# A change to a kernel

A Trainium2 kernel in raw Bass. Each change is traced through the code before it is run; then its result is given, and at the end why.

## The inputs

From the reference program:

~~~python
kernel_name = 'mk_cond_resid_d4_seqx_r4_29bfe0'
~~~

The reference program's inputs, by name, type and shape:

~~~text
x: float32 [64, 64, 256]
cond_1024: float32 [64, 256]
L0_cond_Wq: float32 [256, 256]
L0_cond_bq: float32 [256]
L0_cond_Wk_is: float32 [256, 256]
L0_cond_bk_is: float32 [256]
L0_cond_Wv_is: float32 [256, 256]
L0_cond_bv_is: float32 [256]
L0_cond_Wg: float32 [256, 1024]
L0_cond_bg: float32 [1024]
L0_cond_Wk_cs: float32 [256, 256]
L0_cond_bk_cs: float32 [256]
L0_cond_Wv_cs: float32 [256, 256]
L0_cond_bv_cs: float32 [256]
L0_cond_Wo_is: float32 [256, 256]
L0_cond_bo_is: float32 [256]
L0_cond_Wo_cs: float32 [256, 256]
L0_cond_bo_cs: float32 [256]
L0_cond_Wgate: float32 [512, 256]
L0_cond_bgate: float32 [256]
L0_cond_W1: float32 [256, 1024]
L0_cond_b1: float32 [1024]
L0_cond_W2: float32 [1024, 256]
L0_cond_b2: float32 [256]
L0_cond_ln1_g: float32 [256]
L0_cond_ln1_b: float32 [256]
L0_cond_ln2_g: float32 [256]
L0_cond_ln2_b: float32 [256]
L0_cond_Wout: float32 [256, 256]
L0_cond_bout: float32 [256]
L1_cond_Wx: float32 [256, 256]
L1_cond_Wh: float32 [256, 256]
L1_cond_b: float32 [256]
L2_cond_Wx: float32 [256, 1024]
L2_cond_Wh: float32 [256, 1024]
L2_cond_b: float32 [1024]
L3_cond_conv_b: float32 [256]
L3_cond_Wp: float32 [256, 128]
L3_cond_bp: float32 [128]
L3_cond_Ws: float32 [256, 64]
L3_cond_bs: float32 [64]
L3_cond_A_log: float32 [64]
L3_cond_dt_log: float32 [64]
L3_cond_Wo: float32 [64, 256]
L3_cond_bo: float32 [256]
~~~

## The kernel

This version passes the check below. Parts that the changes do not touch are left out, as marked.

~~~python
from contextlib import ExitStack
import concourse.bass as bass
from concourse import mybir
ALU = mybir.AluOpType
ACT = mybir.ActivationFunctionType
AX = mybir.AxisListType
F32 = mybir.dt.float32
BF16 = mybir.dt.bfloat16
P = 128
B, T, D = 64, 64, 256
H, DH, NK = 16, 16, 4
KT = D // P
HG = P // DH
CB = 8
CN = CB * T
NCH = B // CB
PAIRS = CB // 2
# ... lines 18 to 23 left out
def cond_resid_kernel(nc, a, out):
    ctx = ExitStack()
    with ctx:
        def sem(name):
            return ctx.enter_context(nc.semaphore(name))
        arena = ctx.enter_context(nc.sbuf_tensor("arena", [P, 52800], F32))
        psum = ctx.enter_context(nc.psum_tensor("psum", [P, 8, 512], F32))
        taken = [0]
        def carve(*dims):
            n = 1
            for d in dims:
                n *= d
            v = arena[:, taken[0]:taken[0] + n]
            taken[0] += n
            assert taken[0] <= 52800, taken[0]
            names = "abcd"[:len(dims)]
            if len(dims) == 1:
                return v
            return v.rearrange(f"p ({' '.join(names)}) -> p {' '.join(names)}",
                               **{n: d for n, d in zip(names, dims)})
        ident = carve(P)
        xT_all = carve(KT, T, B)
        phase_start = taken[0]
        overlay = phase_start + (T + B) * D
        wq, wk, wv = carve(KT, D), carve(KT, D), carve(KT, D)
        w_is = carve(KT, 2 * D)
        w_cs = carve(KT, 2 * D)
# ... lines 51 to 59 left out
        kcsT = carve(KT, B, NK)
        kcs_bd = carve(KT, HG, CB * NK)
        vcs_rep = carve(PAIRS, D)
        vcs_bd = carve(PAIRS, D)
        v_bd = carve(CB, H // 2, 2, DH)
        e = carve(2 * 512)
        pT = carve(2 * PAIRS, P)
        contexts = carve(2 * KT, CN)
# ... lines 68 to 75 left out
        ffT = carve(KT, CN)
        hT = carve(FT, CN)
        xres = carve(KT, CN)
# ... lines 79 to 81 left out
        assert taken[0] <= overlay
        taken[0] = overlay
        zT, qT, kT = carve(KT, CN), carve(KT, CN), carve(KT, CN)
        k_bd = carve(KT, HG, CN)
# ... lines 86 to 91 left out
        condT = z_nat[:, 0, 0:KT * B].rearrange("p (k n) -> p k n", k=KT)
        gtT = z_nat[:, 1:3, :].rearrange("p a b -> p (a b)").rearrange("p (j k b) -> p j k b", j=NK, k=KT)
        vcs_nat = lnb[0:B]
        mask_f = x1_res[:, 1, 0:T]
        c_is, c_cs = cols[:, 32:34], cols[:, 34:36]
# ... lines 97 to 104 stand in the diff
        def col(name, k):
            c = COL[name] + k
# ... lines 107 to 197 left out
        def count(value):
            return max(value, 0) if isinstance(value, int) else value
        def apart(eng):
            eng.sem_inc(passed, 1)
        def diag_rows(h):
            return slice(h * DH, (h + 1) * DH)
        kp = "(k p) n -> p k n"
        loads = []
        loads.append((wq, a["L0_cond_Wq"].rearrange(kp, p=P)))
        loads.append((wk, a["L0_cond_Wk_is"].rearrange(kp, p=P)))
        loads.append((wv, a["L0_cond_Wv_is"].rearrange(kp, p=P)))
        loads.append((zT, a["xT"].rearrange(kp, p=P)[:, :, 0:CN]))
        loads.append((cols[:, 0:NCOLS], a["cols0"]))
        first_loads, loads = loads, []
        loads.append((condT, a["condT"].rearrange(kp, p=P)))
        loads.append((wg, a["L0_cond_Wg"].rearrange(kp, p=P)))
        loads.append((bgc, a["bg_cols"]))
        loads.append((wvcs, a["L0_cond_Wv_cs"].rearrange(kp, p=P)))
        loads.append((wkcs, a["L0_cond_Wk_cs"].rearrange(kp, p=P)))
        loads.append((mask_f, a["mask"]))
        loads.append((hmask, a["hmask"]))
        loads.append((ident, a["ident"]))
        loads.append((vmask, a["vmask"]))
        cond_loads, loads = loads, []
        loads.append((w_is[:, :, 0:D], a["L0_cond_Wo_is"].rearrange(kp, p=P)))
        loads.append((w_cs[:, :, 0:D], a["L0_cond_Wo_cs"].rearrange(kp, p=P)))
        loads.append((wog_is, a["Wo_isT"].rearrange(kp, p=P)))
        loads.append((wog_cs, a["Wo_csT"].rearrange(kp, p=P)))
        loads.append((wgate, a["L0_cond_Wgate"].rearrange(kp, p=P)))
        gate_loads, loads = loads, []
        loads.append((w1, a["L0_cond_W1"].rearrange(kp, p=P)))
        loads.append((w2, a["L0_cond_W2"].rearrange(kp, p=P)))
        loads.append((wout, a["L0_cond_Wout"].rearrange(kp, p=P)))
        loads.append((ln1_g_row, a["L0_cond_ln1_g"].partition_broadcast(P)))
        loads.append((x1_b_row, a["L0_cond_ln1_b"].partition_broadcast(P)))
        loads.append((x1_res[:, 0, :], a["L0_cond_b2"].partition_broadcast(P)))
        loads.append((bias3[:, 2 * D:3 * D], a["L0_cond_bgate"].partition_broadcast(P)))
        LD_W = 16 * len(loads)
        LD_GATE = 16 * len(gate_loads)
# ... lines 237 to 255 stand in the diff
        cc, fc, ig, tc, h2n = carve(P), carve(P), carve(P), carve(P), carve(P)
        brow = carve(5 * D)
        bparts = carve(5 * D // 2).bitcast(BF16)
        bpart = carve(5 * D // 2).bitcast(BF16)
        ones = carve(B // 2).bitcast(BF16)
# ... lines 261 to 273 stand in the diff
        bpart_done = sem("bpart_done")
        brest_done = sem("brest_done")
# ... lines 276 to 288 left out
        tc_done = sem("tc_done")
        h2_done = sem("h2_done")
# ... lines 291 to 302 stand in the diff
        cvt_ps = sem("cvt_ps")
        cvt_done = sem("cvt_done")
# ... lines 305 to 311 left out
        v_done = sem("v_done")
        col3 = sem("col3")
# ... lines 314 to 330 stand in the diff
                step(t, t % 2)
            with eng.Fori(2, T // 2 - 1) as i:
# ... lines 333 to 338 left out
        def since(t, begin):
            return not isinstance(t, int) or t >= begin
        def sp_tail(sp):
            def load(landed, dst, src):
                sp.dma_start(dst, src).then_inc(landed, 16)
            sp.wait_ge(pv_ps, PAIRS * NCH)
            load(ld_bias, brow[:, 0:D], a["L1_cond_b"].partition_broadcast(P))
            load(ld_bias, brow[:, D:5 * D], a["L2_cond_b"].partition_broadcast(P))
            load(ld2, wx1, a["L1_cond_Wx"].rearrange(kp, p=P))
            load(ld2, wh1, a["L1_cond_Wh"].rearrange(kp, p=P))
            load(ld2, h1T, a["condT"].rearrange(kp, p=P))
            load(ld2, h2T, a["condT"].rearrange(kp, p=P))
            for k in range(KT):
# ... lines 352 to 394 stand in the diff
                return [psum[64 * h:64 * h + 64, bank, 0:n] for h in range(2)]
            def l1_x(t, r):
                pe.wait_ge(x1s_done, t + 1)
                pe.wait_ge(h1_done, count(t - 1))
                for h, o in enumerate(halves(r, P)):
                    mm(o, ones, bparts[:, h * P:(h + 1) * P], start=True, stop=False)
                for k in range(KT):
                    for h, o in enumerate(halves(r, P)):
                        mm(o, x1s[r][:, k, :], wx1[:, k, h * P:(h + 1) * P], start=False, stop=False)
            def l1_h(t, r):
                pe.wait_ge(h1t_done, t)
                for k in range(KT):
                    for h, o in enumerate(halves(r, P)):
                        x = mm(o, h1T[:, k, :], wh1[:, k, h * P:(h + 1) * P], start=False, stop=k == 1)
                x.then_inc(a1_ps, 1)
            def l2_part(r, k, src, w):
                for h in range(2):
                    x = mm(psum[64 * h:64 * h + 64, 2 + r, :], src[:, k, :], w[:, k, :, h * P:(h + 1) * P],
                           start=False, stop=w is wh2 and k == 1)
                return x
            def l2_bias(t, r):
                pe.wait_ge(x2_done, t + 1)
                pe.wait_ge(g_done, count(t - 1))
                bp = bparts[:, D:5 * D].rearrange("p (g n) -> p g n", g=4)
                for h in range(2):
                    mm(psum[64 * h:64 * h + 64, 2 + r, :], ones, bp[:, :, h * P:(h + 1) * P], start=True, stop=False)
# ... lines 421 to 424 left out
            def turn_h1(t):
# ... lines 426 to 428 left out
                pe.transpose(psum[:, 4, 0:P], h1n, ident).then_inc(h1t_ps, 1)
            def turn_h2(t):
                pe.wait_ge(h2_done, t + 1)
# ... lines 432 to 451 stand in the diff
                if before(t, T - 1):
                    turn_h1(t + 1)
                if before(t, T):
                    l2_part(r, 1, x2s[r], wx2)
                if since(t, 1):
# ... lines 457 to 462 stand in the diff
            l1_x(0, 0)
            l1_h(0, 0)
# ... lines 465 to 472 stand in the diff
                for k in range(KT):
                    for h in range(2):
# ... lines 475 to 502 stand in the diff
                    n = 4 * j + g
                    h, i = g // 2, g % 2
                    pe.wait_ge(cvt_done, count(2 * (n - 1)))
                    for b in range(4):
                        q = h * 32 + j * CB + i * 4 + b
                        x = pe.transpose(psum[:, n % 2, b * P:(b + 1) * P], conv[:, :, q], ident)
# ... lines 509 to 511 left out
                if j > 1:
                    out_rows(4 * (j - 2) + 3)
# ... lines 514 to 520 stand in the diff
                            x = mm(psum[64 * h:64 * h + 64, 6 + w, :], wp[:, k, w * NS:(w + 1) * NS],
                                   cvT[h][:, k, :], start=k == 0, stop=k == 1)
# ... lines 523 to 525 left out
        def dve_tail(dve):
            tt = dve.tensor_tensor
            def cell(t):
# ... lines 529 to 531 left out
                tt(fc, ifo[:, 1, :], cc, ALU.mult).then_inc(fc_done, 1)
                dve.wait_ge(g_done, t + 1)
                tt(ig, ifo[:, 0, :], gg, ALU.mult).then_inc(ig_done, 1)
                dve.wait_ge(fc_done, t + 1)
                dve.wait_ge(ig_done, t + 1)
                tt(cc, fc, ig, ALU.add).then_inc(c_done, 1)
# ... lines 538 to 542 left out
            def layer1_out(t, r):
                dve.wait_ge(a2_ps, count(t - 1))
                dve.wait_ge(x3_done, count(t - 1))
                dve.wait_ge(x1s_done, t + 1)
                tt(x2s[r], h1T_ps, x1s[r], ALU.add).then_inc(x2_done, 1)
            def hidden(t, r):
                dve.wait_ge(tc_done, t + 1)
                dve.wait_ge(h2t_ps, t)
                tt(h2n, ifo[:, 2, :], tc, ALU.mult).then_inc(h2_done, 1)
                dve.wait_ge(h2t_ps, t + 1)
# ... lines 553 to 559 stand in the diff
            def step(t, r):
                if since(t, 1):
                    cell(t - 1)
                if before(t, T - 1):
                    copy_h1(t + 1)
                if since(t, 1):
# ... lines 566 to 575 stand in the diff
                                  ).then_inc(u_done, 1)
            dve.wait_ge(col3, 1)
            dve.scalar_tensor_tensor(out=cols3[:, 9:11], in0=cols3[:, 3:5], scalar=0.0, in1=cols3[:, 7:9],
                                     op0=ALU.max, op1=ALU.add).then_inc(col3, 1)
            dve.wait_ge(col3, 2)
            tt(cols3[:, 11:12], cols3[:, 9:10], cols3[:, 10:11], ALU.mult).then_inc(col3, 1)
            dve.wait_ge(col3, 3)
            dve.tensor_scalar(cols3[:, 12:13], cols3[:, 11:12], -1.0, 1.0, ALU.mult, ALU.add
                              ).then_inc(col3, 1)
            dve.wait_ge(u_ps, 4)
            dd = decay_data.rearrange("p (b t) -> p b t", t=T)
            dve.memset(dd, 1.0).then_inc(col3, 1)
            dve.wait_ge(col3, 5)
# ... lines 589 to 597 stand in the diff
                dve.wait_ge(ln_done, j + 1)
                dve.scalar_tensor_tensor(out=bt[:, r, :], in0=bt[:, r, :], scalar=0.0, in1=soft[:, r, :], op0=ALU.max,
                                         op1=ALU.add).then_inc(sp_done, 1)
            def drive(j):
                dve.wait_ge(sp_done, j + 1)
                dve.scalar_tensor_tensor(out=u[:, j, :], in0=u[:, j, :], scalar=cols3[:, 10:11], in1=bt[:, j % 2, :],
                                         op0=ALU.mult, op1=ALU.mult).then_inc(v_done, 1)
            def scan(j):
                dve.wait_ge(v_done, j + 1)
                dve.wait_ge(col3, 7)
                dve.wait_ge(yy_done, count(j - 1))
                dve.tensor_tensor_scan(st3[:, j % 2, :], decay_data, u[:, j, :], 0.0, ALU.mult, ALU.add
                                       ).then_inc(scan_done, 1)
            def read_out(j):
                dve.wait_ge(scan_done, j + 1)
# ... lines 613 to 663 stand in the diff
                a2 = psum[:, 2 + r, :].rearrange("p (g n) -> p g n", g=4)
                act.wait_ge(a2_ps, t + 1)
                act.wait_ge(h2_done, t)
                ac(ifo, a2[:, 0:3], ACT.Sigmoid).then_inc(ifo_done, 1)
                ac(gg, a2[:, 3], ACT.Tanh).then_inc(g_done, 1)
            def layer1(t, r):
                act.wait_ge(a1_ps, t + 1)
                act.wait_ge(h1t_ps, t)
                ac(h1n, psum[:, r, 0:P], ACT.Tanh).then_inc(h1_done, 1)
# ... lines 673 to 683 stand in the diff
                if before(t, T - 1):
# ... lines 685 to 707 stand in the diff
                act.wait_ge(sp_done, count(j - 1))
                log_part(soft[:, r, :], bt[:, r, :], j + 1).then_inc(ln_done, 1)
# ... lines 710 to 715 stand in the diff
                pool.wait_ge(a1_ps, count(t - 1))
                apart(pool)
                pool.tensor_copy(x1s[r], xT_all[:, :, bass.ds(t, 1), :].rearrange("p k o b -> p k (o b)")
                                 ).then_inc(x1s_done, 1)
            def keep(t, r):
                pool.wait_ge(x3_done, t + 1)
                apart(pool)
                pool.tensor_copy(xT_all[:, :, bass.ds(t, 1), :].rearrange("p k o b -> p k (o b)"), x3s[r]
                                 ).then_inc(x3all_done, 1)
            pool.wait_ge(xout_done, KT * NCH)
            for t in range(4):
                stage(t, t % 2)
            keep(0, 0)
            with pool.Fori(2, T // 2) as i:
                stage(2 * i, 0)
                keep(2 * i - 3, 1)
                stage(2 * i + 1, 1)
# ... lines 733 to 743 stand in the diff
            step(0, None, 1)
            step(1, 0, 2)
            with eng.Fori(2, NCH - 1) as c:
# ... lines 747 to 750 left out
        def _(sp):
            def load(landed, dst, src):
                sp.dma_start(dst, src).then_inc(landed, 16)
            def load_zt(n):
                sp.wait_ge(v_ps, 2 * n)
                apart(sp)
                load(ld_zt, zT, a["xT"].rearrange(kp, p=P)[:, :, bass.ds(n * CN, CN)])
            def load_vcs(c):
                apart(sp)
                src = vcs_dram.rearrange("j (i s) n -> s j i n", s=2)[:, :, bass.ds(c * PAIRS, PAIRS), :]
                for half in range(2):
                    for j in range(NK):
                        sp.dma_start(vcs_rep[64 * half + j:64 * half + 64:NK],
                                     src[half, j].unsqueeze(0).broadcast_to([H, PAIRS, D])).then_inc(ld_vcs, 16)
            def spread_k(c):
                sp.wait_ge(zero_done, 1)
                apart(sp)
                sp.wait_ge(kt_done, KT * (c + 1))
                apart(sp)
                sp.wait_ge(scores_ps, PAIRS * c)
                for h in range(HG):
                    sp.dma_start(k_bd[diag_rows(h), :, h, :], kT[diag_rows(h)]).then_inc(ld_kbd, 16)
# ... lines 773 to 779 left out
            sp.wait_ge(vcs_done, NK)
            sp.dma_start(vcs_dram.rearrange("j b n -> b j n"), vcs_nat).then_inc(st_vcs, 16)
            sp.wait_ge(st_vcs, 16)
# ... lines 783 to 786 left out
            def step(c, q, n):
                if n is not None and since(n, 2):
                    load_zt(n)
                if q is not None:
                    sp.wait_ge(iz_done, PAIRS * q)
                    apart(sp)
                    load(ld_zn, z_nat, a["x_nat"].rearrange("(c i p) n -> c p i n", i=PAIRS, p=P)[q])
                    sp.wait_ge(xout_done, KT * q)
                    apart(sp)
                    load(ld_xr, xres, a["xT"].rearrange(kp, p=P)[:, :, bass.ds(q * CN, CN)])
                if n is not None:
                    sp.wait_ge(vcsbd_done, n)
# ... lines 799 to 803 left out
        def _(pe):
            mm = pe.matmul
# ... lines 806 to 839 left out
            def bias_rows():
# ... lines 841 to 843 left out
                for i, c_ in enumerate((c_is, c_cs)):
                    for k in range(KT):
                        x = mm(psum[:, 7, i * D + k * P:i * D + (k + 1) * P], c_[:, k:k + 1].broadcast_to([P, P]),
                               ident, start=True, stop=True)
# ... lines 848 to 903 left out
            def transposes(c, p):
# ... lines 905 to 910 left out
                pe.transpose(cspT_ps, cs_e.rearrange("p a b -> p (a b)"), ident).then_inc(pt_ps, 1)
# ... lines 912 to 929 left out
            def project(q, i, nq):
# ... lines 931 to 937 left out
                if i >= 2:
                    pe.wait_ge(abias_done, count(PAIRS * q + i - 1))
                bank = 4 + 2 * (i % 2)
# ... lines 941 to 957 left out
            def ff_up(q, i):
# ... lines 959 to 963 left out
                if i >= 4:
                    pe.wait_ge(gelu_done, count(FT * q + i - 3))
# ... lines 966 to 1059 left out
        def layer_norm(dve, q, ks):
# ... lines 1061 to 1066 left out
            dve.tensor_scalar(ve, mv[:, :, 1], EPS, None, ALU.add).then_inc(ves, 1)
# ... lines 1068 to 1072 left out
        def _(dve):
            tt, ts = dve.tensor_tensor, dve.tensor_scalar
            def setup():
                dve.wait_ge(ld_cond, LD_COND)
                dve.tensor_copy(mask_l[:], ident[:, 0:T]).then_inc(mask_done, 1)
                dve.tensor_copy(mask_r[:], mask_f).then_inc(mask_done, 1)
                dve.wait_ge(gt_ps, 1)
                tt(gtT.rearrange("p j k b -> p (j k) b"), psum[:, 6, :].rearrange("p (a b) -> p a b", b=B),
                   bgc.unsqueeze(2).broadcast_to([P, NK * KT, B]), ALU.add).then_inc(gt_done, 1)
# ... lines 1082 to 1086 left out
                for g in range(KT):
                    ts(kcsT[:, g].rearrange("p b j -> p j b"),
                       psum[:, 7, g * 256:(g + 1) * 256].rearrange("p (j b) -> p j b", b=B),
                       col("bk_cs", g), None, ALU.add).then_inc(kcs_done, 1)
            def gate_weights():
# ... lines 1092 to 1096 left out
                tt(c_is, psum[:, 6, 0:2], cols[:, COL["bo_is"]:COL["bo_is"] + 2], ALU.add).then_inc(cst_done, 1)
                tt(c_cs, psum[:, 6, 2:4], cols[:, COL["bo_cs"]:COL["bo_cs"] + 2], ALU.add).then_inc(cst_done, 1)
            def bias_rows():
                dve.wait_ge(ld_w, LD_W)
                tt(x1_b_row, x1_b_row, x1_res[:, 0, :], ALU.add).then_inc(half_done, 1)
# ... lines 1102 to 1106 left out
            def qkv(n):
                dve.wait_ge(scores_ps, PAIRS * n)
                for g in range(KT):
                    dve.wait_ge(kq_ps, 4 * n + 3 + g)
                    ts(qT[:, g, :], psum[:, 6 + g, :], col("bq", g), None, ALU.add).then_inc(qt_done, 1)
# ... lines 1112 to 1124 left out
            def shift(c, p):
                u = PAIRS * c + p + 1
                dve.wait_ge(nmax_done, u)
                dve.wait_ge(pt_ps, count(u - 1))
                tt(e3, s3, nmax.unsqueeze(2).broadcast_to([P, H, T]), ALU.subtract).then_inc(sub_done, 1)
                dve.wait_ge(csmax_done, u)
                tt(cs_e, cs3, csm.unsqueeze(2).broadcast_to([P, H, NK]), ALU.subtract).then_inc(cssub_done, 1)
            def sums(c, p):
                u = PAIRS * c + p + 1
                dve.wait_ge(exp_done, u)
                dve.tensor_reduce(rsum, e3, AX.X, ALU.add).then_inc(rsum_done, 1)
                dve.wait_ge(csexp_done, u)
                dve.tensor_reduce(css, cs_e, AX.X, ALU.add).then_inc(cssum_done, 1)
# ... lines 1138 to 1140 left out
                tt(e3, e3, rinv.unsqueeze(2).broadcast_to([P, H, T]), ALU.mult).then_inc(p_done, 1)
# ... lines 1142 to 1144 left out
                tt(cs_e, cs_e, css.unsqueeze(2).broadcast_to([P, H, NK]), ALU.mult).then_inc(csp_done, 1)
# ... lines 1146 to 1149 left out
            def add_bias(q, i):
                dve.wait_ge(a_ps, PAIRS * q + i + 1)
                dve.wait_ge(f_done, count(PAIRS * q + i - 1))
                banks = psum[:, 4 + 2 * (i % 2):6 + 2 * (i % 2), :].rearrange("p a n -> p (a n)")
                tt(proj3[:, i % 2], banks[:, 0:3 * D], bias3, ALU.add).then_inc(abias_done, 1)
            def fuse(q, i):
# ... lines 1156 to 1159 left out
                dve.scalar_tensor_tensor(out=x3[:, 1], in0=x3[:, 2], scalar=1.0, in1=x3[:, 1], op0=ALU.add,
# ... lines 1161 to 1165 left out
                dve.scalar_tensor_tensor(out=lnb[:, i, :], in0=x3[:, 1], scalar=0.5, in1=x3[:, 0], op0=ALU.mult,
                                         op1=ALU.add).then_inc(f_done, 1)
            def copy_xT(q, turned, bank, dst, g, b, copied):
                for k in range(KT):
                    dve.wait_ge(turned, KT * q + k + 1)
                    ts(dst[:, k, :], psum[:, bank + k, :], col(g, k), col(b, k), ALU.mult, ALU.add
                       ).then_inc(copied, 1)
            def add_ff(q, i):
# ... lines 1174 to 1177 left out
                tt(lnb[:, i, :], psum[:, 4 + i, 0:D], x1_res[:, i, :], ALU.add).then_inc(y_done, 1)
            def residual(q):
                dve.wait_ge(ld_xr, 16 * (q + 1))
                for m in range(KT):
                    dve.wait_ge(wout_ps, KT * q + m + 1)
                    dve.scalar_tensor_tensor(
                        out=xT_all[:, m, :, bass.ds(q * CB, CB)].rearrange("p t b -> p b t"),
                        in0=psum[:, 6 + m, :].rearrange("p (b t) -> p b t", t=T), scalar=col("bout", m),
                        in1=xres[:, m, :].rearrange("p (b t) -> p b t", t=T), op0=ALU.add,
                        op1=ALU.add).then_inc(xout_done, 1)
            def split_biases():
                dve.wait_ge(ld_bias, 32)
                dve.wait_ge(bones, 3)
                for i in range(3):
                    row = slice(32 * i, 32 * i + 1)
                    dve.wait_ge(brest_done, i)
                    dve.tensor_copy(bparts[row], brow[row]).then_inc(bpart_done, 1)
                    if i < 2:
                        dve.tensor_copy(bpart, brow).then_inc(bpart_done, 1)
                        dve.wait_ge(bpart_done, 2 * i + 2)
                        tt(brow, brow, bpart, ALU.subtract).then_inc(brest_done, 1)
            def step(c, q, n):
                for p in range(PAIRS):
# ... lines 1201 to 1209 left out
                    if p == 1 and q is not None and since(q, 1):
# ... lines 1211 to 1267 left out
        def _(act):
            ac = act.activation
            def keys(n):
                act.wait_ge(ld_kbd, 16 * HG * n)
                for g in range(KT):
                    act.wait_ge(kq_ps, 4 * n + g + 1)
                    ac(kT[:, g, :], psum[:, 4 + g, :], ACT.Identity, bias=col("bk_is", g)).then_inc(kt_done, 1)
            def values(n):
                act.wait_ge(pv_ps, PAIRS * n)
                act.wait_ge(v_ps, 2 * n + 1)
                for half in range(2):
                    for h2 in range(2):
                        dst, src = values_of(0, half, h2)
                        ac(dst, src, ACT.Copy).then_inc(v0_done, 1)
            def exps(c, p):
                u = PAIRS * c + p + 1
                act.wait_ge(sub_done, u)
                ac(e, e, ACT.Exp, scale=SCALE).then_inc(exp_done, 1)
                act.wait_ge(cssub_done, u)
                ac(cs_e, cs_e, ACT.Exp, scale=SCALE).then_inc(csexp_done, 1)
            def copies(c, p):
                u = PAIRS * c + p + 1
                act.wait_ge(pt_ps, u)
                act.wait_ge(pv_ps, count(u - 1))
                ac(pT[:, 4:8, :], pT_ps[:, 4:8, :], ACT.Copy).then_inc(pt1_done, 1)
                if p == 0 and isinstance(c, int) and c == 0:
                    act.wait_ge(zero_done, 2)
                for half in range(2):
                    d = slice(half * 64, half * 64 + 64)
                    ac(cs_pT[d, d], cspT_ps[:, d], ACT.Copy).then_inc(cspt_done, 1)
            def copy_contexts(c, p):
# ... lines 1299 to 1301 left out
                ac(contexts[:, :, p * P:(p + 1) * P], contexts_ps, ACT.Copy).then_inc(ctx_done, 1)
            def gate(q, i):
                act.wait_ge(abias_done, PAIRS * q + i + 1)
                g = proj3[:, i % 2, 2 * D:3 * D]
                ac(g, g, ACT.Tanh, scale=0.5).then_inc(th_done, 1)
# ... lines 1307 to 1353 left out
        def _(pool):
            tt = pool.tensor_tensor
# ... lines 1356 to 1379 left out
            def mix(q, i):
# ... lines 1381 to 1383 left out
                tt(x3[:, 1], x3[:, 1], x3[:, 0], ALU.subtract).then_inc(dd_done, 1)
# ... lines 1385 to 1387 left out
                tt(x3[:, 0], x3[:, 0], z_nat[:, i, :], ALU.add).then_inc(iz_done, 1)
            def tail(q, p):
                if p == 0:
# ... lines 1391 to 1393 left out
                    tt(rstd, ve, neg_half, ALU.pow).then_inc(rstd1, 1)
# ... lines 1395 to 1404 left out
                if p == 3:
                    pool.wait_ge(ve2, q + 1)
                    tt(rstd, ve, neg_half, ALU.pow).then_inc(rstd2, 1)
# ... lines 1408 to 1454 left out
~~~

## The check

Each version is built for the chip and then run in the instruction-level simulator with its race detector on. The run must end, and the outputs must be finite and agree with the reference within bounds. A version can fail by a data race, a semaphore race, a deadlock, NaN or inf, wrong values, a read of memory that it has not written, or a refusal by the build. The simulator fills memory that was never written with NaN and refuses most reads of bytes that still belong to an earlier tile. The race detector takes semaphore waits and drains, with what follows from them, as order. Queue order serves between TensorE's matmuls and transposes, except in the row-tile case below; on another engine it does not order a compute instruction's write after an earlier compute instruction's read, whatever the distance. It also counts as data races, when nothing orders them, two engines on one PSUM bank and 32-partition quadrant, reads included; two matmuls from different row tiles of one tiling mode into one bank and quadrant; and two Pool instructions in which different Q7 cores both read or both write the same 16 partitions, the cores being counted from each operand's start partition. A wait on an engine's compute instruction covers its earlier compute instructions. Most reads of SBUF or PSUM bytes last written under another tensor's name are refused, padding included.

## Change 1, to the kernel above

~~~diff
--- before.py
+++ after.py
@@ -97,8 +97,7 @@
         mask_l = ctx.enter_context(nc.sbuf_tensor("mask_l", [P, T], BF16))
         mask_r = ctx.enter_context(nc.sbuf_tensor("mask_r", [P, T], BF16))
         vcs_dram = nc.dram_tensor("vcs_dram", (NK, B, D), F32, kind="Internal").ap()
-        x3_dram = nc.dram_tensor("x3_dram", (T, B, D), F32, kind="Internal").ap()
-        x3r_dram = nc.dram_tensor("x3r_dram", (T, B, D), F32, kind="Internal").ap()
+        taps_dram = nc.dram_tensor("taps_dram", (D, P), F32, kind="Internal").ap()
         COL = {name: 2 * i for i, name in enumerate(COLS0)}
         NCOLS = 2 * (len(COLS0) - 1) + FT
         bgc = proj3[:, 0, 0:8]
@@ -237,19 +236,23 @@
         LD_FIRST = 16 * len(first_loads)
         LD_COND = 16 * len(cond_loads)
         taken[0] = phase_start
-        toeplitz = carve(T, D)
-        x3r = carve(B, D)
-        assert taken[0] == overlay
+        toeplitz = carve(P, T)
+        x3r = carve(P, B)
+        cp_rows, cp_cols = carve(D), carve(KT, P)
+        decay_data = carve(CN)
+        cvT = carve(KT, CN), carve(KT, CN)
+        bt, ct, soft, st3, y3 = (carve(2, CN) for _ in range(5))
+        out_rows_sb = carve(16, 2, D)
+        assert taken[0] <= overlay
+        taken[0] = overlay
         ws, wp, wo3 = carve(KT, NS), carve(KT, 2 * NS), carve(D)
-        cols3 = carve(16)
+        cols3 = carve(18)
         buffers = taken[0]
         wx1, wh1 = carve(KT, D), carve(KT, D)
         wx2, wh2 = carve(KT, 4, D), carve(KT, 4, D)
         x1s = [carve(KT, B), carve(KT, B)]
         x2s = [carve(KT, B), carve(KT, B)]
-        x3pair = carve(KT, 2, B)
-        x3s = [x3pair[:, :, r, :] for r in range(2)]
-        x3n = carve(D)
+        x3s = [carve(KT, B), carve(KT, B)]
         h1T, h2T = carve(KT, B), carve(KT, B)
         h1n = carve(P)
         ifo, gg = carve(3, P), carve(P)
@@ -261,13 +264,6 @@
         taken[0] = buffers
         conv = carve(P, B)
         u = carve(4, CN)
-        taken[0] = P
-        decay_data = carve(CN)
-        cvT = carve(KT, CN), carve(KT, CN)
-        bt, ct, soft, st3, y3 = (carve(2, CN) for _ in range(5))
-        taken[0] = phase_start + T * D
-        x3t = carve(B // 2, D)
-        bo_row = carve(D)
         ld2 = sem("ld2")
         ld_toe = sem("ld_toe")
         bones = sem("bones")
@@ -291,12 +287,12 @@
         h2t_ps = sem("h2t_ps")
         h2t_done = sem("h2t_done")
         x3_done = sem("x3_done")
-        x3_ps = sem("x3_ps")
-        x3n_done = sem("x3n_done")
+        ld_cp = sem("ld_cp")
+        cp_ps = sem("cp_ps")
+        cp_done = sem("cp_done")
+        st_cp = sem("st_cp")
         x3all_done = sem("x3all_done")
         ld3 = sem("ld3")
-        ld_x3r = sem("ld_x3r")
-        ld_x3t = sem("ld_x3t")
         u_ps = sem("u_ps")
         u_done = sem("u_done")
         conv_ps = sem("conv_ps")
@@ -314,17 +310,13 @@
         scan_done = sem("scan_done")
         yy_done = sem("yy_done")
         yo_ps = sem("yo_ps")
-        xb_done = sem("xb_done")
-        o_done = sem("o_done")
+        bo_done = sem("bo_done")
+        o_done = [sem(f"o_done_{r}") for r in range(2)]
         st_out = sem("st_out")
-        st_x3 = sem("st_x3")
         st_x3r = sem("st_x3r")
         conv_done = [sem(f"conv_done_{r}") for r in range(2)]
         LD2 = 16 * 8
-        LATE = 3 * T // 4
-        def tiles(g):
-            j, h = g // 2, g % 2
-            return slice(16 * h + 4 * j, 16 * h + 4 * j + 4)
+        LD3 = 16 * 11
         STEPS = T
         def wave(eng, step):
             for t in range(4):
@@ -352,43 +344,37 @@
                 load(ld2, wx2[:, k], a["L2_cond_Wx"].rearrange("(k p) (g n) -> k p g n", p=P, n=D)[k])
                 load(ld2, wh2[:, k], a["L2_cond_Wh"].rearrange("(k p) (g n) -> k p g n", p=P, n=D)[k])
             load(ld3, ws, a["L3_cond_Ws"].rearrange(kp, p=P))
-            load(ld3, wp, a["L3_cond_Wp"].rearrange(kp, p=P))
+            for r in range(2):
+                load(ld3, wp[64 * r:64 * r + 64],
+                     a["L3_cond_Wp"].rearrange("(r c p) n -> r p c n", r=2, p=64)[r])
             for h in range(2):
                 load(ld3, wo3[64 * h:64 * h + 64], a["L3_cond_Wo"])
-            load(ld3, cols3[:, 0:7], a["cols3"])
+            load(ld3, cols3[:, 0:5], a["cols3"][:, 0:5])
+            for r in range(2):
+                for c in range(2):
+                    sp.dma_start(cols3[64 * r:64 * r + 64, 5 + c:6 + c], a["cols3"][64 * c:64 * c + 64, 5 + r:6 + r],
+                                 allow_slow_non_contiguous=True).then_inc(ld3, 16)
+            sp.dma_start(cols3[:, 13:15], a["L3_cond_bo"].rearrange("(k p) -> p k", p=P),
+                         allow_slow_non_contiguous=True).then_inc(ld3, 16)
             sp.wait_ge(xout_done, KT * NCH)
-            cp = a["cond_pad"]
-            load(ld_toe, toeplitz[0:T].rearrange("p t d -> p (t d)"),
-                 bass.AP(cp.tensor, D, [[D, T], [1, T * D]]))
-            def store(t):
-                sp.wait_ge(x3n_done, t + 1)
-                apart(sp)
-                sp.dma_start(x3_dram[bass.ds(t - 1, 2)].rearrange("o b n -> (o b) n"), x3n).then_inc(st_x3, 16)
-                for r in range(2):
-                    sp.dma_start(x3r_dram[bass.ds(T - t - r, 1)].rearrange("o b n -> (o b) n"),
-                                 x3n[B * r:B * (r + 1)]).then_inc(st_x3r, 16)
-            store(1)
-            with sp.Fori(1, LATE // 2) as i:
-                store(2 * i + 1)
-            sp.wait_ge(st_x3r, 16 * LATE)
-            load(ld_x3r, x3r[T - LATE:T], x3r_dram[T - LATE:T])
-            with sp.Fori(LATE // 2, T // 2) as i:
-                store(2 * i + 1)
-            sp.wait_ge(st_x3, 8 * T)
-            sp.wait_ge(st_x3r, 16 * T)
-            load(ld_x3r, x3r[0:T - LATE], x3r_dram[0:T - LATE])
-            sp.wait_ge(conv_ps, 16)
-            x3_tiles = x3_dram.rearrange("t (i s) n -> s t i n", s=2)
-            load(ld_x3t, bo_row, a["L3_cond_bo"].partition_broadcast(P))
-            for g in range(8):
-                for h in range(2):
-                    load(ld_x3t, x3t[T * h:T * h + T, 4 * g:4 * g + 4, :], x3_tiles[h][:, tiles(g), :])
-            out_tiles = out.rearrange("(i h) t n -> (h t) i n", h=2)
-            for g in range(8):
-                sp.wait_ge(o_done, 2 * (g + 1))
-                sp.dma_start(out_tiles[:, tiles(g), :], x3t[:, 4 * g:4 * g + 4, :]
-                             ).then_inc(st_out, 16)
-            sp.wait_ge(st_out, 16 * 8)
+            load(ld_cp, cp_rows, a["cond_pad"])
+            sp.wait_ge(cp_done, 1)
+            sp.dma_start(taps_dram.rearrange("(k p) j -> p k j", p=P), cp_cols).then_inc(st_cp, 16)
+            sp.wait_ge(st_cp, 16)
+            for r in range(2):
+                load(ld_toe, toeplitz[64 * r:64 * r + 64],
+                     bass.AP(taps_dram.tensor, r * P * P + 1, [[1, T], [P, P], [1, T]]))
+            for t in range(T):
+                sp.wait_ge(x3_done, t + 1)
+                for k in range(KT):
+                    row = 64 * k + T - 1 - t
+                    sp.dma_start(x3r[row:row + 1], x3s[t % 2][:, k, :]).then_inc(st_x3r, 16)
+            out_tiles = out.rearrange("b t n -> (b t) n").rearrange("(m q p) n -> m p q n", q=2, p=P)
+            for m in range(16):
+                j, h, i = m // 4, m // 2 % 2, m % 2
+                sp.wait_ge(o_done[m % 2], m // 2 + 1)
+                sp.dma_start(out_tiles[8 * h + 2 * j + i], out_rows_sb[:, m]).then_inc(st_out, 16)
+            sp.wait_ge(st_out, 16 * 16)
         def pe_tail(pe):
             mm = pe.matmul
             def halves(bank, n):
@@ -432,20 +418,11 @@
                 pe.wait_ge(h2t_done, t)
                 pe.wait_ge(x3_done, t)
                 pe.transpose(psum[:, 5, 0:P], h2n, ident).then_inc(h2t_ps, 1)
-            def turn_x3(t):
-                pe.wait_ge(x3_done, t + 1)
-                pe.wait_ge(x3n_done, t - 1)
-                apart(pe)
-                for k in range(KT):
-                    x = pe.transpose(psum[:, 6, k * P:(k + 1) * P], x3pair[:, k].rearrange("p r b -> p (r b)"), ident)
-                x.then_inc(x3_ps, 2)
             def step(t, r):
                 if since(t, 1):
                     l2_h(t - 1, 1 - r)
                 if before(t, T - 1):
                     l1_h(t + 1, 1 - r)
-                if since(t, 2) and r == 1:
-                    turn_x3(t - 2)
                 if before(t, T):
                     l2_bias(t, r)
                     l2_part(r, 0, x2s[r], wx2)
@@ -457,6 +434,10 @@
                     turn_h2(t - 1)
                 if before(t, T - 2):
                     l1_x(t + 2, r)
+            pe.wait_ge(ld_cp, 16)
+            for k in range(KT):
+                x = pe.transpose(psum[:, 6, k * P:(k + 1) * P], cp_rows[:, k * P:(k + 1) * P], ident)
+            x.then_inc(cp_ps, 1)
             pe.wait_ge(ld2, LD2)
             pe.wait_ge(bones, 3)
             pe.wait_ge(bpart_done, 5)
@@ -465,8 +446,7 @@
             l1_x(1, 1)
             turn_h1(0)
             wave(pe, step)
-            turn_x3(T - 1)
-            pe.wait_ge(ld3, 16 * 5)
+            pe.wait_ge(ld3, LD3)
             pe.wait_ge(x3all_done, T)
             for j in range(4):
                 pe.wait_ge(u_done, count(j - 1))
@@ -475,28 +455,39 @@
                         rhs = xT_all[:, k, :, h * 32 + j * CB:h * 32 + (j + 1) * CB].rearrange("p t b -> p b t")
                         x = mm(psum[64 * h:64 * h + 64, j % 2, :], ws[:, k, :], rhs, start=k == 0, stop=k == 1)
                 x.then_inc(u_ps, 1)
-            pe.wait_ge(ld_toe, 16)
-            pe.wait_ge(ld_x3r, 32)
-            for i in range(P // 8):
-                pe.wait_ge(conv_done[i % 2], count((i - 4) // 2 + 1))
+            pe.wait_ge(ld_toe, 32)
+            pe.wait_ge(st_x3r, 32 * T)
+            for i in range(8):
+                for r in range(2):
+                    pe.wait_ge(conv_done[r], count(i - 1))
                 for j in range(8):
-                    for h in range(2):
-                        d = h * P + 8 * i + j
-                        x = mm(psum[64 * h:64 * h + 64, 2 + i % 4, j * B:(j + 1) * B], toeplitz[0:T, :, d],
-                               x3r[0:T, :, d], start=True, stop=True)
+                    for r in range(2):
+                        for c in range(2):
+                            d = 64 * c + 8 * i + j
+                            x = mm(psum[64 * c:64 * c + 64, 2 + 2 * (i % 2) + r, j * B:(j + 1) * B],
+                                   toeplitz[64 * r:64 * r + 64, d, :], x3r[64 * r:64 * r + 64, d, :],
+                                   start=True, stop=True)
                 x.then_inc(conv_ps, 1)
             pe.wait_ge(u_done, 4)
             pe.wait_ge(conv_done[0], 8)
             pe.wait_ge(conv_done[1], 8)
+            pe.wait_ge(bo_done, KT)
             def out_rows(m):
                 j, h, i = m // 4, m // 2 % 2, m % 2
+                bank = 2 + m % 4
+                pe.wait_ge(o_done[m % 2], count(m // 2 - 1))
+                for q in range(2):
+                    b0 = h * 32 + j * CB + 4 * i + 2 * q
+                    for k in range(KT):
+                        mm(psum[:, bank, q * D + k * P:q * D + (k + 1) * P],
+                           xT_all[:, k, :, b0:b0 + 2].rearrange("p t b -> p b t"), ident,
+                           start=q + k == 0, stop=False, is_transpose=True, skip_group_check=True)
                 pe.wait_ge(yy_done, j + 1)
-                pe.wait_ge(o_done, count(m - 3))
                 for q in range(2):
                     t = 2 * i + q
-                    x = mm(psum[:, 2 + m % 4, q * D:(q + 1) * D],
+                    x = mm(psum[:, bank, q * D:(q + 1) * D],
                            y3[64 * h:64 * h + 64, j % 2, t * P:(t + 1) * P], wo3[64 * h:64 * h + 64, :],
-                           start=True, stop=True)
+                           start=False, stop=q == 1, skip_group_check=True)
                 x.then_inc(yo_ps, 1)
             for j in range(4):
                 for g in range(4):
@@ -514,7 +505,6 @@
                 pe.wait_ge(cvt_done, 8 * (j + 1))
                 pe.wait_ge(b_done, j)
                 pe.wait_ge(ct_done, j)
-                pe.wait_ge(x3n_done, T)
                 for w in range(2):
                     for k in range(KT):
                         for h in range(2):
@@ -553,7 +543,7 @@
                 hT_ps = psum[:, 5, 0:P].rearrange("p (k b) -> p k b", k=KT)
                 dve.wait_ge(h2t_done, t)
                 dve.tensor_copy(h2T, hT_ps).then_inc(h2t_done, 1)
-                dve.wait_ge(x3_ps, t - r)
+                dve.wait_ge(st_x3r, count(32 * (t - 1)))
                 dve.wait_ge(x3all_done, count(t - 1))
                 dve.wait_ge(x2_done, t + 1)
                 tt(x3s[r], hT_ps, x2s[r], ALU.add).then_inc(x3_done, 1)
@@ -566,10 +556,12 @@
                     hidden(t - 1, 1 - r)
                 if before(t, T - 1):
                     layer1_out(t + 1, 1 - r)
+            dve.wait_ge(cp_ps, 1)
+            dve.tensor_copy(cp_cols, psum[:, 6, 0:D].rearrange("p (k j) -> p k j", k=KT)).then_inc(cp_done, 1)
             copy_h1(0)
             layer1_out(0, 0)
             wave(dve, step)
-            dve.wait_ge(ld3, 16 * 5)
+            dve.wait_ge(ld3, LD3)
             for j in range(4):
                 dve.wait_ge(u_ps, j + 1)
                 dve.tensor_scalar(u[:, j, :], psum[:, j % 2, :], cols3[:, 0:1], None, ALU.add
@@ -589,9 +581,10 @@
             dve.memset(dd[:, :, 0:1], 0.0).then_inc(col3, 1)
             dve.wait_ge(col3, 6)
             dve.tensor_scalar(dd, dd, cols3[:, 12:13], None, ALU.mult).then_inc(col3, 1)
-            for i in range(0, P // 8, 2):
+            for i in range(8):
                 dve.wait_ge(conv_ps, i + 1)
-                dve.tensor_copy(conv[:, 8 * i:8 * i + 8, :], psum[:, 2 + i % 4, :].rearrange("p (d b) -> p d b", b=B)
+                dve.tensor_copy(conv[:, 8 * i:8 * i + 8, :],
+                                psum[:, 2 + 2 * (i % 2), :].rearrange("p (d b) -> p d b", b=B)
                                 ).then_inc(conv_done[0], 1)
             def softplus(j):
                 r = j % 2
@@ -613,51 +606,46 @@
                 dve.wait_ge(ct_done, j + 1)
                 dve.wait_ge(yo_ps, count(4 * (j - 1)))
                 tt(y3[:, j % 2, :], st3[:, j % 2, :], ct[:, j % 2, :], ALU.mult).then_inc(yy_done, 1)
-            def out_add(m):
-                dve.wait_ge(xb_done, m // 4 + 1)
+            def out_copy(m):
                 dve.wait_ge(yo_ps, m + 1)
-                rows = x3t[:, 2 * m:2 * m + 2, :].rearrange("p a n -> p (a n)")
-                tt(rows, psum[:, 2 + m % 4, :], rows, ALU.add).then_inc(o_done, 1)
+                dve.tensor_copy(out_rows_sb[:, m].rearrange("p q n -> p (q n)"), psum[:, 2 + m % 4, :]
+                                ).then_inc(o_done[0], 1)
             def copy_conv(j, g):
                 n = 4 * j + g
                 conv_t = psum[:, n % 2, :].rearrange("p (b k t) -> p b k t", k=KT, t=T)
                 dve.wait_ge(cvt_ps, n + 1)
                 dve.wait_ge(bc_ps, j)
-                for k in range(KT):
-                    dve.tensor_scalar(
-                        cvT[g // 2][:, k, g % 2 * 256:(g % 2 + 1) * 256].rearrange("p (b t) -> p b t", t=T),
-                        conv_t[:, :, k, :], cols3[:, 5 + k:6 + k], None, ALU.add).then_inc(cvt_done, 1)
+                dve.tensor_scalar(
+                    cvT[g // 2][:, 0, g % 2 * 256:(g % 2 + 1) * 256].rearrange("p (b t) -> p b t", t=T),
+                    conv_t[:, :, 0, :], cols3[:, 5:6], None, ALU.add).then_inc(cvt_done, 1)
+                dve.tensor_scalar(
+                    cvT[g // 2][:, 1, g % 2 * 256:(g % 2 + 1) * 256].rearrange("p (b t) -> p b t", t=T),
+                    conv_t[:, :, 1, :], cols3[:, 6:7], None, ALU.add).then_inc(cvt_done, 1)
             for j in range(4):
                 copy_conv(j, 0)
                 copy_conv(j, 1)
-                if j > 1:
-                    out_add(4 * (j - 2))
                 copy_conv(j, 2)
                 if j > 1:
-                    out_add(4 * (j - 2) + 1)
+                    out_copy(4 * (j - 2))
                 copy_conv(j, 3)
                 if j:
                     softplus(j - 1)
                     drive(j - 1)
-                if j > 1:
-                    out_add(4 * (j - 2) + 2)
-                if j:
                     scan(j - 1)
                     read_out(j - 1)
                 if j > 1:
-                    out_add(4 * (j - 2) + 3)
+                    out_copy(4 * (j - 2) + 2)
                 dve.wait_ge(bc_ps, j + 1)
                 dve.wait_ge(v_done, count(j - 1))
                 dve.tensor_scalar(bt[:, j % 2, :], psum[:, 6, :], cols3[:, 1:2], None, ALU.add
                                   ).then_inc(b_done, 1)
-            for m in (8, 9, 10):
-                out_add(m)
+            out_copy(8)
             softplus(3)
             drive(3)
             scan(3)
             read_out(3)
-            for m in range(11, 16):
-                out_add(m)
+            for m in (10, 12, 14):
+                out_copy(m)
         def act_tail(act):
             ac = act.activation
             def gates(t, r):
@@ -673,11 +661,6 @@
             def cell_tanh(t):
                 act.wait_ge(c_done, t + 1)
                 ac(tc, cc, ACT.Tanh).then_inc(tc_done, 1)
-            def rows(t):
-                act.wait_ge(x3_ps, t + 1)
-                act.wait_ge(st_x3, 8 * (t - 1))
-                act.wait_ge(st_x3r, 16 * (t - 1))
-                ac(x3n, psum[:, 6, 0:D], ACT.Copy).then_inc(x3n_done, 2)
             def step(t, r):
                 if since(t, 1):
                     gates(t - 1, 1 - r)
@@ -685,23 +668,30 @@
                     layer1(t + 1, 1 - r)
                 if since(t, 1):
                     cell_tanh(t - 1)
-                if since(t, 2) and r == 1:
-                    rows(t - 2)
             layer1(0, 0)
             wave(act, step)
-            rows(T - 1)
             def log_part(dst, src, n0):
                 ac(dst, src, ACT.Abs).then_inc(abs_done, 1)
                 act.wait_ge(abs_done, n0 + 1)
                 ac(dst, dst, ACT.Exp, scale=-1.0).then_inc(ex_done, 1)
                 act.wait_ge(ex_done, n0 + 1)
                 return ac(dst, dst, ACT.Ln, bias=1.0)
-            act.wait_ge(ld3, 16 * 5)
+            act.wait_ge(ld3, LD3)
             log_part(cols3[:, 7:9], cols3[:, 3:5], 0).then_inc(col3, 1)
-            for i in range(1, P // 8, 2):
+            act.wait_ge(u_ps, 4)
+            for i in range(8):
+                if i == 1:
+                    for k in range(KT):
+                        x = xT_all[:, k].rearrange("p t b -> p (t b)")
+                        ac(x, x, ACT.Identity, bias=cols3[:, 13 + k:14 + k]).then_inc(bo_done, 1)
                 act.wait_ge(conv_ps, i + 1)
-                ac(conv[:, 8 * i:8 * i + 8, :], psum[:, 2 + i % 4, :].rearrange("p (d b) -> p d b", b=B), ACT.Copy
+                ac(conv[:, 64 + 8 * i:64 + 8 * i + 8, :],
+                   psum[:, 3 + 2 * (i % 2), :].rearrange("p (d b) -> p d b", b=B), ACT.Copy
                    ).then_inc(conv_done[1], 1)
+            def out_copy(m):
+                act.wait_ge(yo_ps, m + 1)
+                ac(out_rows_sb[:, m].rearrange("p q n -> p (q n)"), psum[:, 2 + m % 4, :], ACT.Copy
+                   ).then_inc(o_done[1], 1)
             for j in range(4):
                 r = j % 2
                 act.wait_ge(b_done, j + 1)
@@ -710,6 +700,11 @@
                 act.wait_ge(bc_ps, j + 1)
                 act.wait_ge(yy_done, count(j - 1))
                 ac(ct[:, r, :], psum[:, 7, :], ACT.Tanh, bias=cols3[:, 2:3]).then_inc(ct_done, 1)
+                if j:
+                    out_copy(4 * (j - 1) + 1)
+                    out_copy(4 * (j - 1) + 3)
+            out_copy(13)
+            out_copy(15)
         def pool_tail(pool):
             def stage(t, r):
                 pool.wait_ge(x2_done, count(t - 1))
@@ -733,11 +728,6 @@
                 keep(2 * i - 2, 0)
             for t in range(T - 3, T):
                 keep(t, t % 2)
-            for q in range(4):
-                pool.wait_ge(ld_x3t, 16 * 17)
-                pool.tensor_tensor(x3t[:, 8 * q:8 * q + 8, :], x3t[:, 8 * q:8 * q + 8, :],
-                                   bo_row.unsqueeze(1).broadcast_to([P, 8, D]), ALU.add
-                                   ).then_inc(xb_done, 1)
         block = ctx.enter_context(nc.Block())
         def pipeline(eng, first, step):
             first()
~~~

### Trace

**1. Hunks.**
- DRAM: x3_dram and x3r_dram go; taps_dram (D, P) comes.
- Arena: toeplitz and x3r become (P, T) and (P, B). cp_rows, cp_cols, decay_data, cvT, bt..y3 and out_rows_sb sit below overlay. cols3 has 18 columns, x3s is two buffers, and x3pair, x3n, x3t and bo_row go.
- Semaphores: ld_cp, cp_ps, cp_done, st_cp and bo_done come; o_done is a pair; LD3 = 176; st_x3r now counts SBUF-to-SBUF copies.
- SP: split wp and cols3 loads, taps round trip, two row copies per time step, 16 output stores.
- PE: cp transposes into bank 6, row-tiled conv, residual transposed into the output banks.
- DVE: new wait in `hidden`, cp copy, conv loop, out_copy. ACT: bias add in xT_all, conv half, out_copy. Pool: the `bo_row` add goes.

**2. Space.** Columns below overlay: 8192 + 8192 + 256 + 256 + 512 + 2048 + 5120 + 8192 = 32768. `overlay = phase_start + (T + B) * D` allows 128·256 = 32768, so the assert holds exactly. Above overlay, cols3 gains 2 and x3n gives back 256.

**3. The taps.** Is the DRAM round trip ordered? SP waits `xout_done, KT * NCH`, loads cp_rows, and PE waits `ld_cp, 16`. DVE copies bank 6 after cp_ps, SP stores after `cp_done, 1`, then waits `st_cp, 16` before the toeplitz loads. Bank 6 was last read by DVE's residual, which xout_done covers. The largest address is 16384 + 1 + 63 + 127·128 + 63 = 32767 of 32768: inside, with nothing unwritten.

**4. Channel layout.** conv index 64r + 8i + j on half c is channel 128r + 64c + 8i + j. After transposing, partition 64r + p with k = c is that channel. `"(r c p) n -> r p c n"` puts the same channel there in wp, and cols3[64r + p, 5 + c] comes from `a["cols3"][64 * c:..., 5 + r]`. The three agree.

**5. Conv banks.** Can different row tiles meet in one bank? The bank is `2 + 2 * (i % 2) + r`, so banks 2 and 4 take only r = 0, and 3 and 5 only r = 1. Trip 0 waits for 0, trip 4 for conv_done ≥ 3 on each, trip 7 for ≥ 6; so the bank of i − 2 has been read. DVE and ACT each read their own bank, after conv_ps ≥ i + 1. No collision follows.

**6. Output accumulation.** Four fp32 transposes fill a bank, only `q + k == 0` with start, and then two y matmuls add. The Trainium skill's PSUM page says that first_mm clears a bank's bits over the written quadrants and that an fp32 transpose sets them, so later columns overwrite and y accumulates. Row tile h is fixed per bank: m % 4 of 0, 1 gives h = 0 and 2, 3 gives h = 1. Reuse at m = 4 waits o_done[0] ≥ 1, that is out_copy(0); m = 15 waits o_done[1] ≥ 6, that is out_copy(11). Each o_done member has one incrementing engine.

**7. Residual bias.** ACT rewrites xT_all after `u_ps, 4`, so the u matmuls have read it; u_ps also follows x3all_done ≥ T. PE waits `bo_done, KT` before transposing. Columns 13:15 arrive under ld3. Loads: 1 + 2 + 2 + 1 + 4 + 1 = 11, which is LD3.

**8. Deadlock at the end.** ACT at j = 1 stops at out_copy(1) until yo_ps ≥ 2, which PE produces in its j = 2 trip. That trip needs yy_done ≥ 1 and DVE's copies, and ACT's ln and ct for j = 1 already precede the stop. The last copies, 12 to 15, follow read_out(3), whose ct_done ≥ 4 precedes them. Each printed wait has an earlier producer.

**9. Row copies and st_x3r.** SP runs
`sp.wait_ge(x3_done, t + 1)`, then two copies from `x3s[t % 2]`, each `.then_inc(st_x3r, 16)`, with no wait on st_x3r inside the loop. DVE guards the rewrite of x3s[r] with `dve.wait_ge(st_x3r, count(32 * (t - 1)))`. Does that value name the copies that read x3s[r]?

At t = 0 and 1 it asks for 0, and both buffers are fresh. At t = 2 it asks for 32, meant for the two copies of step 0. But x3_done = 2 already holds when DVE has finished t = 1, so SP may also have issued step 1's two copies. Up to 64 increments are then outstanding on one semaphore; early engine completions of step 1's copies can help bring the count to 32 while step 0's second copy still reads x3s[0] on another engine.

**10. Does another line close it?** x3_done comes from DVE's add alone. `x3all_done, count(t - 1)` covers Pool's read, not the DMA's. `x2_done` has no link to SP. At t = 30 the wait is 928 and SP may have issued 960; at t = 63 it is 1984 against 2016. The same overlap stands on every trip from 2.

Does one SP queue order the copies? The Trainium skill's DMA page says completion is not FIFO per issuing engine, and that two in-flight DMAs sharing a semaphore can satisfy a wait meant for the first; it asks for one semaphore per in-flight slot. Here two slots share st_x3r.

**11. The removed form.** Before, ACT waited for the whole issued count of st_x3 and st_x3r before rewriting x3n, so no later store could fill it. That complete-count wait went with x3n. PE's `st_x3r, 32 * T` is a full total and sound.

**12. Other places.** conv overlays x3s, but its writers follow conv_ps, behind that full total. u overlays brow and bparts, behind u_ps, which follows PE's `bpart_done, 5`. Row copies pair [1, 128, 64] with [128, 64], equal at 8192 elements; the Trainium skill does not say whether the builder takes unequal ranks, so no refusal is derived.

**13. Weighing.** Layout, taps, banks and accumulation hold. The st_x3r wait from t = 2 can be met by increments of different steps' copies, and nothing printed orders them. The overwrite of x3s is its consequence, so a semaphore race is expected to be reported first, with a data race as the second reading.

Verdict before the run: it fails with a semaphore race (chance of passing: 12 in 100).

### Result

The version was refused by the build.

~~~text
AssertionError: matmul: the stationary operand (lhsT) lowers to [[52800, 128], [1, 2], [64, 64]], which must be a [K, M] pattern with exactly one free dimension (got 3 dims including the partition dim); slice or rearrange lhsT so its free dims merge (the compiler back end: "RHS AP can only have one free dimension")
  line 793, in cond_resid_kernel: @block.tensor
  line 1043, in _: pe_tail(pe)
  line 502, in pe_tail: out_rows(4 * (j - 2) + g - 1)
  line 482, in out_rows: mm(psum[:, bank, q * D + k * P:q * D + (k + 1) * P],
~~~

## Trying a fix

The message refuses `lhsT` in `out_rows`. `xT_all` is laid out (KT, T, B), so `xT_all[:, k, :, b0:b0 + 2].rearrange("p t b -> p b t")` has two free dims, [1, 2] and [64, 64], after the partition dim [52800, 128]. They cannot merge: two batches one element apart, then 64 times B apart. The change's new residual transpose set it off; the `u` matmuls use such a view only as moving operand. A repair needs one free dim per stationary operand and rows still in (b, t) order, as `y3` has them: one transpose per batch, into its own 64 partitions. Separately, step 9's fault stands behind the refusal: two in-flight slots share `st_x3r`. Each slot needs its own semaphore, and PE both totals.

~~~diff
--- before.py
+++ after.py
@@ -314,5 +314,5 @@
         o_done = [sem(f"o_done_{r}") for r in range(2)]
         st_out = sem("st_out")
-        st_x3r = sem("st_x3r")
+        st_x3r = [sem(f"st_x3r_{r}") for r in range(2)]
         conv_done = [sem(f"conv_done_{r}") for r in range(2)]
         LD2 = 16 * 8
@@ -369,5 +369,5 @@
                 for k in range(KT):
                     row = 64 * k + T - 1 - t
-                    sp.dma_start(x3r[row:row + 1], x3s[t % 2][:, k, :]).then_inc(st_x3r, 16)
+                    sp.dma_start(x3r[row:row + 1], x3s[t % 2][:, k, :]).then_inc(st_x3r[t % 2], 16)
             out_tiles = out.rearrange("b t n -> (b t) n").rearrange("(m q p) n -> m p q n", q=2, p=P)
             for m in range(16):
@@ -457,5 +457,6 @@
                 x.then_inc(u_ps, 1)
             pe.wait_ge(ld_toe, 32)
-            pe.wait_ge(st_x3r, 32 * T)
+            for r in range(2):
+                pe.wait_ge(st_x3r[r], 16 * T)
             for i in range(8):
                 for r in range(2):
@@ -480,7 +481,8 @@
                     b0 = h * 32 + j * CB + 4 * i + 2 * q
                     for k in range(KT):
-                        mm(psum[:, bank, q * D + k * P:q * D + (k + 1) * P],
-                           xT_all[:, k, :, b0:b0 + 2].rearrange("p t b -> p b t"), ident,
-                           start=q + k == 0, stop=False, is_transpose=True, skip_group_check=True)
+                        for s in range(2):
+                            mm(psum[64 * s:64 * s + 64, bank, q * D + k * P:q * D + (k + 1) * P],
+                               xT_all[:, k, :, b0 + s], ident,
+                               start=q + k == 0, stop=False, is_transpose=True, skip_group_check=True)
                 pe.wait_ge(yy_done, j + 1)
                 for q in range(2):
@@ -544,5 +546,5 @@
                 dve.wait_ge(h2t_done, t)
                 dve.tensor_copy(h2T, hT_ps).then_inc(h2t_done, 1)
-                dve.wait_ge(st_x3r, count(32 * (t - 1)))
+                dve.wait_ge(st_x3r[r], 16 * (t - r))
                 dve.wait_ge(x3all_done, count(t - 1))
                 dve.wait_ge(x2_done, t + 1)
~~~

Each stationary operand becomes 64 elements at step 64, and both halves clear their own quadrants at `q + k == 0`. On slot r, `16 * (t - r)` is every increment issued before step t, so no later copy can fill it; the final totals are 1024 each. Risks are one more semaphore, a refusal of a 64-column transpose, and how transposes without start mix with the row-tiled `y3` matmuls in one bank. The known faults close, so passing is somewhat likelier than not. Chance of passing: 66 in 100.

The patched version was refused by the build.

~~~text
DOES NOT COMPILE: (Matmult: I-2795)Source Kernel "kernel:"File "kernel.py",line 484 [INTERNAL_ERROR] [NCC_IBIR151] PSUM partition on transpose matrix multiplication outputs must be 0, got partition 64 instead!
[cut]
~~~

### A second try, on top of the first

The run shows that the first fault is gone, the stationary operand now being accepted, but that the first patch fell short: it brought a new refusal. NCC_IBIR151 says that the PSUM partition of a transpose's output must be 0 and that it got 64; the message is cut after that. In `out_rows` the loop over s writes `psum[64 * s:64 * s + 64, bank, ...]` with `is_transpose=True`, so s = 1 starts at partition 64. Unpatched, the output began at partition 0. The split has to stay, since (b, t) rows of two batches have no single step. An ordinary matmul may start there, as the `u` and `l2_part` matmuls do, and `lhsT.T @ ident` gives the same rows. A repair therefore drops transpose mode on this call; the other transposes print outputs from partition 0.

~~~diff
--- before.py
+++ after.py
@@ -484,5 +484,5 @@
                             mm(psum[64 * s:64 * s + 64, bank, q * D + k * P:q * D + (k + 1) * P],
                                xT_all[:, k, :, b0 + s], ident,
-                               start=q + k == 0, stop=False, is_transpose=True, skip_group_check=True)
+                               start=q + k == 0, stop=False, skip_group_check=True)
                 pe.wait_ge(yy_done, j + 1)
                 for q in range(2):
~~~

Outputs at partitions 0 and 64 with 128 contraction rows match `l2_part`, so the refusal should go. Each half's first matmul clears its quadrants, later columns find clear bits and overwrite, and the `y3` matmuls then add. Multiplying by `ident` keeps values only if every `xT_all` entry is finite, which the outputs need anyway. The simulator has not yet run, so a race or a group fault in the bank may still be hidden. Chance of passing: 72 in 100.

The patched version passed the check.

The run confirms the plain identity matmuls into both halves; it was not run on a chip. The patch cures the refusal and gives up transpose mode for the residual, with eight matmuls per bank instead of four. No run tested the `st_x3r` split alone. In the first cause, "64 times B apart" should say that t steps B = 64 elements. In the second, "the other transposes print outputs from partition 0" guesses for `cspT_ps`, whose definition is left out. Two sentences of the tries are too strict. "Each slot needs its own semaphore" names one sound repair; a wait by DVE for all `32 * t` increments issued before step t, on the single semaphore, would also be sound. "The split has to stay" holds only while `xT_all` is read in place in its (KT, T, B) layout; a copy in (b, t) order would give one free dimension without a split.

## Why change 1 failed

The rule that decides the case comes from the build's own message: a stationary operand may have one free dimension. Before the change, `turn_x3` kept it by transposing `x3pair[:, k].rearrange("p r b -> p (r b)")`, whose two dimensions merge. The first try met a second rule, stated by NCC_IBIR151: a transpose's output starts at PSUM partition 0. An ordinary matmul is free of it.

On a chip. The build refuses this version, so no program exists and nothing reaches a chip.

The trace in hindsight. Step 6 went wrong. It took "Four fp32 transposes fill a bank" as given and examined bits and row tiles, never the shape of the new stationary operand. Step counts from `carve(KT, T, B)`, with the build's rule for lhsT, show the refusal. Step 12 raised a builder question only for the row copies, and step 13 passed the layout as sound.

Steps 9 and 10 found a second fault by argument. At t = 2 the wait for 32 can be filled by step 1's increments, which are ordered neither after that wait nor after the increments meant to be counted. No run shows this fault, since the build refused the version first. In the patched version each slot has its own semaphore: DVE waits `16 * (t - r)` on `st_x3r[r]`, and PE waits `16 * T` on both.

To carry over. When a change gives a sliced or permuted view to a matmul or transpose as its stationary operand, write out its [step, count] pairs from the buffer's `carve` order and check that the free dimensions merge into one, before tracing any synchronisation. If the view is split and the pieces stay in transpose mode, check that each piece's output starts at PSUM partition 0.
